# A change to a kernel

A Trainium2 kernel in raw Bass. Each change is traced through the code before it is run; then its result is given, and at the end why.

## The inputs

From the reference program:

~~~python
kernel_name = 'mk_gnn_resnorm_d4_gnn_r16_52db4a'
~~~

The reference program's inputs, by name, type and shape:

~~~text
x: float32 [6250, 64]
src: int32 [200000]
dst: int32 [200000]
edge_attr_32: float32 [200000, 32]
edge_weight: float32 [200000]
L0_gnn_W1: float32 [64, 256]
L0_gnn_al1: float32 [4, 64]
L0_gnn_ar1: float32 [4, 64]
L0_gnn_b1: float32 [4, 64]
L0_gnn_W2: float32 [64, 256]
L0_gnn_al2: float32 [4, 64]
L0_gnn_ar2: float32 [4, 64]
L0_gnn_b2: float32 [4, 64]
L1_gnn_W0: float32 [64, 64]
L1_gnn_b0: float32 [64]
L1_gnn_W1: float32 [64, 64]
L1_gnn_b1: float32 [64]
L1_gnn_W2: float32 [64, 64]
L1_gnn_b2: float32 [64]
L1_gnn_Wf: float32 [256, 64]
L1_gnn_bf: float32 [64]
L3_gnn_W1: float32 [64, 64]
L3_gnn_b1: float32 [64]
L3_gnn_We1: float32 [32, 64]
L3_gnn_be1: float32 [64]
L3_gnn_bias1: float32 [64]
L3_gnn_W2: float32 [64, 64]
L3_gnn_b2: float32 [64]
L3_gnn_We2: float32 [32, 64]
L3_gnn_be2: float32 [64]
L3_gnn_bias2: float32 [64]
L3_gnn_g1: float32 [64]
L3_gnn_beta1: float32 [64]
L3_gnn_g2: float32 [64]
L3_gnn_beta2: float32 [64]
~~~

## The kernel

This version passes the check below. Parts that the changes do not touch are left out, as marked.

~~~python
import numpy as np
import concourse.bass as bass
from concourse import mybir
from contextlib import ExitStack
F32 = mybir.dt.float32
I32 = mybir.dt.int32
F16 = mybir.dt.float16
BF16 = mybir.dt.bfloat16
ALU = mybir.AluOpType
ACT = mybir.ActivationFunctionType
AX = mybir.AxisListType
N = 6250
E = 200000
F = 64
H = 4
ED = 32
P = 128
EC = 1568
EP = P * EC
WN = 10
WG = 5
NG = 5
GN = WN * WG
BN = GN * NG
NT = BN // 2
T = N // NT
B = N // BN
NW = N // WN
NGR = N // GN
CH = 3
CAP = CH * P
WH = H * WN
TW = 3
KEY = 510
KPN = KEY // WN
REC = 5
XC = F + 1 + H
EF = ED + 2
EC3 = CH * EF
AGG = F + 1
QC = 1 + 2 * F
GS = 3
OHS = 5
KILO = 1024
TH = T // 2
NSL = 3
UNIT = 6
LOW = 2048.0
TQ = -(-WG * WH // 32)
EWS = 512.0
XTOP = 14
BK = 16
BLK = P * BK
NBLK = EP // BLK
RING = 3
LEAD = 6
HEAD = 16
STEPS = 8
BQ = 32
PER_BLOCK = STEPS * NGR // NBLK
BIG = 1.0e30
RND = 12582912.0
LN_EPS = 1e-05
BN_EPS = 1e-05
def build(nc, a):
    ctx = ExitStack()
    with ctx:
        def dram(name, shape, dt=F32):
            return nc.dram_tensor(name, shape, dt, kind="Internal").ap()
        def sem(name):
            return ctx.enter_context(nc.semaphore(name))
# ... lines 72 to 85 left out
        SB = 53000
        arena = ctx.enter_context(nc.sbuf_tensor("arena", [P, SB], F32))
        top = [0]
        def at(off, parts, *dims):
            n = int(np.prod(dims))
            assert off + n <= SB, (off, n)
            v = arena[0:parts, off:off + n]
            if len(dims) == 1:
                return v
            names = "abcde"[:len(dims)]
            return v.rearrange(f"p ({' '.join(names)}) -> p {' '.join(names)}",
                               **{names[i]: dims[i] for i in range(1, len(dims))})
        def new(parts, *dims):
            off = top[0]
            top[0] += (int(np.prod(dims)) + 7) // 8 * 8
            return at(off, parts, *dims)
# ... lines 102 to 127 left out
        er_sb = new(NT, T, H)
        wgat = new(AGG, H, AGG)
        vw = new(F, 2, 2 * H)
        gbias = new(NT, H * F)
# ... lines 132 to 146 left out
        top_b = new(P, 2, TQ * BQ)
        top_s = new(TW * WH, 2)
        diag = new(TW * WH, 2, TW * WH)
        gd = new(P, GS, WG * CH, WH)
        grh = new(P, NG, WG * CH, WH)
        gst = new(AGG, NG, H, GN)
        top_o = new(P, 3, WH)
        ov_agg = new(AGG, WH)
        oh_top = top[0]
        col_oh = new(P, OHS, CH, T * WN // 2).bitcast(F16)
# ... lines 157 to 198 left out
        top[0] = over
        agg_sl = new(AGG, NG, H, BN)
        srec = new(NT, 2, H)
        yv = new(NT, NG, 2, H * F)
# ... lines 203 to 245 left out
        def weight_slot(off):
            return at(off, P, NG * T * GN // 2).bitcast(F16).rearrange("p (g l t n) -> p g l t n", g=NG, l=2, n=GN)
        def count_slot(off):
            return at(off, P, NG * T * GN // 2).bitcast(F16).rearrange("p (g t n) -> p g t n", g=NG, n=GN)
# ... lines 250 to 253 left out
        bank = [ctx.enter_context(nc.psum_tensor(f"bank{i}", [P, 512], F32)) for i in range(8)]
        def bc(ap, axis, n):
            v = ap.unsqueeze(axis)
            shape = list(v.shape)
            shape[axis] = n
            return v.to_broadcast(shape)
        S = {}
        def s(name):
            if name not in S:
                S[name] = sem(name)
            return S[name]
        for names in (
# ... lines 266 to 268 left out
            "onehot_made rows_weighted adj_psum adj_evacuated seg_evacuated ov_loaded ov_onehot ov_weighted ov_psum ov_added "
            "ov_stored logits_made exp_made win_psum win_evac "
            "ga_loaded ga_top ga_topt ga_diag ga_topp ga_logits ga_exp ga_psum ga_added "
            "ga_stored gat_psum gat_y gat_tanh gat_h gat_hT gat_hTc gat_v gat_xt "
# ... lines 273 to 291 left out
        def edge_rows(dram_ap, off):
            return dram_ap[bass.ds(off, CAP), :].rearrange("(p c) f -> p (c f)", c=CH)
        def nodes(dram_ap):
            return dram_ap.rearrange("(t p) f -> p t f", p=NT)
        def flat(ap):
            k = len(ap.shape) - 1
            if k == 1:
                return ap
            names = "abcde"[:k]
            return ap.rearrange(f"p {' '.join(names)} -> p ({' '.join(names)})")
        def wait_reg(eng, semaphore, value):
            eng.wait_ge(semaphore, value)
            eng.sem_inc(s(f"passed_{'sp' if eng is nc.sync else 'pool'}"), 1)
        def rounds(eng, count, peel=True):
            if peel:
                yield 0
            with eng.Fori(int(peel), count) as i:
                yield i
        def rounds_to_last(eng, count):
            yield 0
            with eng.Fori(1, count - 1) as i:
                yield i
            yield count - 1
        def range_from_one(eng, count):
            with eng.Fori(1, count) as i:
                yield i
        def batches(eng):
            for i in rounds(eng, B // UNIT):
                for u in range(UNIT):
                    yield i, u
            yield B // UNIT, 0
        def pieces(n):
            return 2 * B if n < 3 else B
        def kept(n):
            return n in (1, 2, 4, 5)
        def way(n):
            return -1 if n % 3 == 1 else 1
        def first_slot(n):
            return (first_slot(n - 1) + way(n - 1) * (pieces(n - 1) - 1)) % NSL if kept(n) else 0
        def slot_of(n, j):
            return (first_slot(n) + way(n) * j) % NSL
        def uses_until(n, slot):
            return sum(1 for m in range(n) for j in range(pieces(m)) if slot_of(m, j) == slot)
        def slot_uses(n, i, piece):
            slot = slot_of(n, piece)
            per = (2 * UNIT if n < 3 else UNIT) // NSL
            uses = i * per + (uses_until(n, slot) + piece // NSL)
            return slot, uses, uses + (1 - sum(1 for m in range(n + 1) if kept(m)))
        def halves(n):
            return (0, 1) if way(n) > 0 else (1, 0)
        def block_of(n, i, u):
            return i * UNIT + u if way(n) > 0 else i * -UNIT + (B - 1 - u)
        def first(b):
            return isinstance(b, int) and b == 0
        PREP = {name: i + 1 for i, name in enumerate(("wgat_cleared", "v_made", "ptr_rows_wanted", "ew_max", "ew_top", "rec_made", "ptr_made", "items_made", "pace_made"))}
# ... lines 347 to 381 left out
        def table_rows():
            return table_d.rearrange("(p t) f -> p t f", p=NT)
        def logit_weights_sync(sp):
            for l in range(2):
                sp.dma_start(wv[:, l, :], a[f"L0_gnn_W{l + 1}"]).then_inc(s("weights_loaded"), 16)
                for i, n in enumerate(("al", "ar")):
                    sp.dma_start(alr[:, 2 * l + i, :], a[f"L0_gnn_{n}{l + 1}"].rearrange("h f -> (h f)").unsqueeze(0).to_broadcast([F, H * F])).then_inc(s("weights_loaded"), 16)
        def gat_weights_sync(sp, layer):
            if layer:
                sp.wait_ge(s("gat_done"), 1)
            else:
                sp.wait_ge(s("prep_step"), PREP["wgat_cleared"])
            sp.dma_start(wgat[0:F, :, 0:F], a[f"L0_gnn_W{layer + 1}"].rearrange("k (h f) -> k h f", h=H)).then_inc(s("wgat_loaded"), 16)
            sp.dma_start(gbias, a[f"L0_gnn_b{layer + 1}"].rearrange("h f -> (h f)").unsqueeze(0).to_broadcast([NT, H * F])).then_inc(s("wgat_loaded"), 16)
        def table_sync(sp, layer):
            sp.wait_ge(s("table_made"), layer + 1)
            sp.dma_start(table_rows(), xt).then_inc(s("table_stored"), 16)
        def offsets(engine, b, g):
            return nc.values_load_multi_w_load_instructions(
                ptr_row[0:1, bass.ds(b * (NG * WG) + g * WG, WG)], engines=(engine,), min_val=0, max_val=EP - CAP,
                skip_runtime_bounds_check_because="a start is a count of edges of at most E = 200000, and E + CAP is below EP")[1]
        def win_sync(sp, layer):
            def records(b, x):
                wait_reg(sp, rec_used[x], b + layer * B)
                if x in ADJ[layer]:
                    wait_reg(sp, adj_used[x], b)
                offs = offsets(mybir.EngineType.SP, b, x)
                for w in range(WG):
                    sp.dma_start(rec_sl[:, x, w, :], edge_rows(rec_d, offs[w])).then_inc(rec_loaded[x], 16)
                    if x in ADJ[layer]:
                        sp.dma_start(ef_sl[:, built_before(layer, x), w, :], edge_rows(a["edge_features"], offs[w])).then_inc(adj_loaded[x], 16)
# ... lines 413 to 415 left out
            for b in rounds_to_last(sp, B):
                for g in range(NG):
                    if g + AHEAD < NG:
                        records(b, g + AHEAD)
                    elif not (isinstance(b, int) and b == B - 1):
                        records(b + 1, g + AHEAD - NG)
                    blocks = sp.value_load(need_row[0:1, bass.ds(b * (NG * WG) + g * WG + WG - 1, 1)], min_val=1, max_val=NBLK)
                    wait_reg(sp, s("msg_ready"), blocks + layer * NBLK)
                    done = b * NG + (NGR * layer + g - NG + 1)
                    if not (isinstance(done, int) and done <= 0):
                        wait_reg(sp, s("win_psum"), done)
                    sp.dma_start(er_sl[:, g, :], er_d[bass.ds(b * BN + g * GN, GN), :].rearrange("n h -> (n h)").unsqueeze(0).to_broadcast([P, GN * H])).then_inc(rows_loaded[g], 16)
# ... lines 428 to 434 left out
                sp.wait_ge(win_stored[g], 16 * B * (layer + 1))
            for i in range(2):
                sp.wait_ge(top_stored[i], 16 * (NG_PAR[i] * B) * (layer + 1))
            for i in range(3):
                sp.wait_ge(adj_stored[i], stage_stores(layer + 1, 0, i))
        NG_PAR = ((NG + 1) // 2, NG // 2)
        ADJ = (tuple(range(0, NG, 2)), tuple(range(1, NG, 2)))
        ADJ_BASE = (0, B * len(ADJ[0]))
        def groups_before(layer, b, i):
            return b * len(ADJ[layer]) + (ADJ_BASE[layer] + i)
        def windows_before(layer, b, n):
            return b * (len(ADJ[layer]) * WG) + (ADJ_BASE[layer] * WG + n)
        def built_before(layer, g):
            return sum(1 for x in ADJ[layer] if x < g)
        def built_through(layer, g):
            return built_before(layer, g + 1) if g >= 0 else built_before(layer, g + 1 + NG) - len(ADJ[layer])
        def per_group(layer):
            return len(ADJ[layer]) * WG // NG
        def cycle(layer):
            return len(ADJ[layer]) * WG
        def steps_of(layer, g):
            return range(per_group(layer) * g, per_group(layer) * (g + 1))
        def owner(layer, n):
            return ADJ[layer][(n % cycle(layer)) // WG], n % WG
        def step_group(layer, x, w):
            return (built_before(layer, x) * WG + w) // per_group(layer)
        def keys_due(layer, g):
            return [x for x in range(NG) if g == (min(x, step_group(layer, x, 0)) if x in ADJ[layer] else x)]
        def records_done(layer, g):
            return [x for x in range(NG) if g == (max(x, step_group(layer, x, WG - 1)) if x in ADJ[layer] else x)]
        def pair(n):
            return ((bank[0], bank[1]), (bank[2], bank[3]), (bank[5], bank[7]))[n % 3]
        seg_sum = bank[4][0:EC3, 0:WG * CH * WN]
        seg_chunks = seg_sum.rearrange("p (w c j) -> p c w j", c=CH, j=WN)
        def group_sums(group):
            return seg_t[:, bass.ds(group * GN, GN)].rearrange("p (w j) -> p w j", j=WN)
        agg_sum = bank[6][0:AGG, 0:WG * WH]
        def none_before(b, n):
            return isinstance(b, int) and b == 0 and n < 0
        def former_group(g):
            return next(x for x in range(g - 1, g - NG - 1, -1) if (x % NG) % GS == g % GS)
        def wait_some(eng, semaphore, value):
            if not (isinstance(value, int) and value <= 0):
                eng.wait_ge(semaphore, value)
        def stage_stores(layer, b, slot):
            return b * 32 + 32 * sum(B for l in range(layer) if slot < len(ADJ[l]))
        LOADS = 16 * WG
        ROWS = 16 * (WG + 1)
        AHEAD = 1
        def adj_window(d, group, node):
            return d[bass.ds(group, 1), :, :, bass.ds(node, WN)].rearrange("a p t n -> p (a t) n")
        def weight_window(group, node, i):
            return adj_w_d[bass.ds(group, 1), :, i // 2, i % 2, :, bass.ds(node, WN)].rearrange("a p t n -> p (a t) n")
        def item(eng, row, k, top_):
            return eng.value_load(items[0:1, bass.ds(k + row * NW, 1)], min_val=0, max_val=top_)
        def adj_overflow_sync(sp):
            count = sp.value_load(n_items, min_val=0, max_val=NW)
            with sp.If(count > 0):
                sp.wait_ge(s("ov_cleared"), 1)
                with sp.Fori(0, NGR) as group:
                    sp.dma_start(adj_k_d[bass.ds(group, 1), :, :, :].rearrange("a p t n -> p (a t n)"), zeros).then_inc(s("ov_zeroed"), 16)
                sp.wait_ge(s("ov_zeroed"), 16 * NGR)
                with sp.Fori(0, count) as k:
                    off = item(sp, 0, k, EP - CAP)
                    group = item(sp, 2, k, NGR - 1)
                    node = item(sp, 3, k, GN - WN)
                    sp.dma_start(rec_sl[:, 0, 0, :], edge_rows(rec_d, off)).then_inc(s("ov_loaded"), 16)
                    sp.dma_start(ef_sl[:, 0, 0, :], edge_rows(a["edge_features"], off)).then_inc(s("ov_loaded"), 16)
                    for i in range(4):
                        sp.dma_start(ov_w[:, i // 2, i % 2], weight_window(group, node, i)).then_inc(s("ov_loaded"), 16)
                    for d, o in ((adj_c_d, ov_c), (adj_k_d, ov_k)):
                        sp.dma_start(o.rearrange("p (t n) -> p t n", n=WN), adj_window(d, group, node)).then_inc(s("ov_loaded"), 16)
                    sp.wait_ge(s("ov_added"), k + 1)
# ... lines 508 to 512 left out
        def agg_window(node):
            return agg_d[:, :, bass.ds(node, WN)]
        def win_overflow_sync(sp, layer):
            count = sp.value_load(n_items, min_val=0, max_val=NW)
            with sp.If(count > 0):
                with sp.Fori(0, count) as k:
                    off = item(sp, 0, k, EP - CAP)
                    win = item(sp, 1, k, NW - 1)
                    node = win * WN
                    tops = max_d[:, bass.ds(win * WH, WH)]
                    sp.dma_start(rec_sl[:, 0, 0, :], edge_rows(rec_d, off)).then_inc(s("ga_loaded"), 16)
                    sp.dma_start(rows_sl[:, 0, 0].rearrange("p c x -> p (c x)"), edge_rows(msg_d, off)).then_inc(s("ga_loaded"), 16)
                    sp.dma_start(er_sl[:, 0, 0:WN * H], er_d[bass.ds(node, WN), :].rearrange("n h -> (n h)").unsqueeze(0).to_broadcast([P, WN * H])).then_inc(s("ga_loaded"), 16)
                    sp.dma_start(top_o[:, 0, :], tops.to_broadcast([P, WH])).then_inc(s("ga_loaded"), 16)
                    sp.dma_start(ov_agg.rearrange("p (h n) -> p h n", h=H), agg_window(node)).then_inc(s("ga_loaded"), 16)
                    sp.wait_ge(s("ga_added"), ga_base(sp, layer) + k + 1)
# ... lines 529 to 531 left out
        def ga_base(eng, layer):
            return eng.value_load(n_items, min_val=0, max_val=NW) if layer else 0
        def gat_banks(u):
            return ((bank[0], bank[1]), (bank[2], bank[3]), (bank[6], bank[7]))[u % 3]
        def gat_sync(sp, layer):
            for i in rounds(sp, B // NG, layer == 0):
                for u in range(NG):
                    sp.wait_ge(agg_used[u], i + layer * (B // NG))
                    sp.dma_start(agg_sl[:, u], agg_d[:, :, bass.ds(i * (NG * BN) + u * BN, BN)]).then_inc(agg_loaded[u], 16)
# ... lines 541 to 556 left out
        CONV_W = 16 * (6 + 4 + 1 + 12 + 6)
        def extra_sync(sp, n):
            count = sp.value_load(n_items, min_val=0, max_val=NW)
            with sp.If(count > 0):
                sp.wait_ge(s("cv_done"), n + 1)
                with sp.Fori(0, B) as b:
                    sp.dma_start(c_slots[0], adj_k_d[bass.ds(b * NG, NG), :, :, :].rearrange("g p t n -> p g t n")).then_inc(s("ex_loaded"), 16)
                    wait_reg(sp, s("ex_psum"), b + ((n - 3) * B + 1))
                if kept(n):
                    again = [block_of(n, 0, j) for j in range(NSL) if slot_of(n, j) == 0][0]
                    sp.dma_start(c_slots[0], adj_c_d[again * NG:(again + 1) * NG, :, :, :].rearrange("g p t n -> p g t n")).then_inc(s("ex_again"), 16)
        def conv_sync(sp, n):
            for i, u in batches(sp):
                b = block_of(n, i, u)
                for at_, half in enumerate(halves(n) if n < 3 else (0,)):
                    piece = u * (2 if n < 3 else 1) + at_
                    if kept(n) and first(i) and piece < NSL:
                        continue
                    slot, uses, loads = slot_uses(n, i, piece)
                    if not (isinstance(uses, int) and uses == 0):
                        wait_reg(sp, cv_used[slot], uses)
                    if n < 3:
                        if n == 0 and slot == 2 and first(i):
                            sp.wait_ge(s("pn_copied"), B)
                        for g in range(NG):
                            sp.dma_start(flat(w_slots[slot][:, g]), adj_w_d[bass.ds(b * NG + g, 1), :, half, :, :, :].rearrange("g p l t n -> p (g l t n)")).then_inc(cv_loaded[slot], 16)
                    else:
                        if n == 3 and slot == 2 and first(i):
                            sp.wait_ge(s("low_free"), 1)
                        for g in range(NG):
# ... lines 587 to 626 left out
        def blocks_pool(pool, layer):
            g_ = nc.gpsimd
            uses_before = [layer * len(range(i, NBLK, RING)) for i in range(RING)]
            def store(j, i, uses):
                wait_reg(pool, gathered[i], uses * (16 * BK) + 16 * BK)
                g_.dma_start(msg_d[bass.ds(j * BLK, BLK), :].rearrange("(p k) f -> p (k f)", k=BK), ring[:, i]).then_inc(msg_stored[i], 16)
            def ready(i, uses):
                wait_reg(pool, msg_stored[i], uses * 16 + 16)
                pool.sem_inc(s("msg_ready"), 1)
            def block(j, i, uses, former):
                if not isinstance(j, int) or j >= RING or layer:
                    place = pool.value_load(pace_row[0:1, layer, bass.ds(j, 1)], min_val=1, max_val=HEAD + 2 * NGR * STEPS + PER_BLOCK)
                else:
# ... lines 640 to 642 left out
                for k in range(BK):
                    if place is not None and k % 2 == 0:
                        wait_reg(pool, s("dve_step"), place + k * PER_BLOCK // BK)
                    g_.indirect_dma_start(ring[:, i, k * XC:(k + 1) * XC], None, table_d, bass.IndirectOffsetOnAxis(
                        ap=idx_cur[:, i, k:k + 1], axis=0)).then_inc(gathered[i], 16)
                    if former is not None and k == BK // 8:
                        store(j - 1, (i - 1) % RING, former)
                    if former is not None and k == BK // 2:
                        ready((i - 1) % RING, former)
            def former_uses(it, i):
                return it + uses_before[(i - 1) % RING] - (1 if i == 0 else 0)
# ... lines 654 to 658 left out
            for it in (rounds(pool, NBLK // RING) if layer else range_from_one(pool, NBLK // RING)):
                for i in range(RING):
                    block(it * RING + i, i, it + uses_before[i], None if first(it) and i == 0 else former_uses(it, i))
            it = NBLK // RING
            for i in range(NBLK % RING):
# ... lines 664 to 668 left out
        def _(pool):
            consts_pool(pool)
            pool.wait_ge(s("prep_step"), PREP["rec_made"])
            for layer in range(2):
                blocks_pool(pool, layer)
        v = nc.vector
        def power_of_two(d, out, value):
            v.tensor_scalar(out.bitcast(I32), value.bitcast(I32), 0x7F800000, None, ALU.bitwise_and)
            d.drain()
        def over_power(out, power, log):
            v.tensor_scalar(out.bitcast(I32), power.bitcast(I32), -1.0, float((log + 254) << 23), ALU.mult, ALU.add)
# ... lines 680 to 724 left out
        def ptr_vector(d):
            d.wait_ge(s("heads_loaded"), 16)
            d.wait_ge(s("consts_made"), 2)
            v.tensor_copy(heads_f, heads.bitcast(I32))
            d.drain()
            for c in range(5):
                v.tensor_scalar(junk, heads_f, thr[:, c:c + 1], None, ALU.is_lt, ALU.add, accum_out=cnt[:, c:c + 1])
                d.drain()
            v.tensor_scalar(cnt, cnt, -1.0, 0.0, ALU.add, ALU.max)
            d.drain()
            v.tensor_copy(rowi, cnt).then_inc(s("prep_step"), 1)
# ... lines 736 to 808 left out
        def own_chunks_vector(d):
            d.wait_ge(s("consts_made"), 1)
            for c in range(CH):
                v.tensor_reduce(own_chunk[:, c:c + 1], ident[0:EC3, c * EF:(c + 1) * EF], AX.X, ALU.add)
        def logit_weights_vector(d):
            v.memset(wgat, 0.0)
            d.drain()
            v.memset(wgat[F:AGG, :, F:AGG], 1.0)
            d.drain().then_inc(s("prep_step"), 1)
            d.wait_ge(s("weights_loaded"), 16 * 6)
# ... lines 819 to 826 left out
        def table0_vector(d):
            d.wait_ge(s("x_loaded"), 16)
            v.tensor_copy(xt[:, :, 0:F], x_sb)
            v.memset(xt[:, :, F:F + 1], 1.0)
            d.wait_ge(s("el_psum"), 1)
            e = bank[7][0:NT, 0:T * 2 * H].rearrange("p (t k) -> p t k", k=2 * H)
            v.tensor_copy(xt[:, :, F + 1:XC], e[:, :, 0:H])
            v.tensor_copy(er_sb, e[:, :, H:2 * H])
            d.drain().then_inc(s("table_made"), 1)
        def one_hots(d, slot, rec, key, c):
            v.tensor_scalar(col_oh[:, slot, c, :], iota_key, key, None, ALU.is_equal)
            v.tensor_scalar(row_oh[:, slot, c, 2, :], iota_lo, rec[:, c * REC + 1:c * REC + 2], None, ALU.is_equal)
        def keys(d, par, recs, wn, nw):
            r = recs.rearrange("p w (c r) -> p w c r", r=REC)
            n = nw * CH
            v.scalar_tensor_tensor(ckey[:, par, 0:n].rearrange("p (w c) -> p w c", c=CH), bc(wn, 2, CH), -float(KPN), r[:, :, :, 0], ALU.mult, ALU.add)
            v.tensor_tensor(cdl[:, 0:n].rearrange("p (w c) -> p w c", c=CH), r[:, :, :, 4], bc(wn, 2, CH), ALU.subtract)
            d.drain()
            v.tensor_tensor(coh[:, par, 0:n, :], bc(cdl[:, 0:n], 2, WN), bc(iota_wn, 1, n), ALU.is_equal)
        def paced(d, step):
            drained = d.drain()
            if step:
                drained.then_inc(s("dve_step"), step)
# ... lines 850 to 869 left out
        def tops(d, out):
            v.transpose(top_q, top_e)
            d.drain()
            v.tensor_reduce(top_p, top_q.rearrange("p (c i) -> p c i", i=BQ), AX.X, ALU.max)
            d.drain()
            for q in range(P // BQ):
                v.tensor_copy(top_r[:, q, :], top_p[q * BQ:(q + 1) * BQ, :])
            d.drain()
            for q in range(P // BQ):
                v.tensor_reduce(top_m[q * BQ:(q + 1) * BQ, :], top_r.rearrange("p q c -> p c q"), AX.X, ALU.max)
            d.drain()
            v.transpose(out.rearrange("p (c i) -> p c i", i=BQ), bc(top_m, 2, BQ))
        def diagonals(d, nw, topt):
            for i in range(-(-nw // TW)):
                k = min(TW, nw - i * TW) * WH
                v.tensor_reduce(top_s[0:k, i:i + 1], topt[0:k, i * P:(i + 1) * P], AX.X, ALU.max)
            d.drain()
            for i in range(-(-nw // TW)):
                k = min(TW, nw - i * TW) * WH
                v.tensor_scalar(diag[0:k, i, 0:k], ident[0:k, 0:k], top_s[0:k, i:i + 1], None, ALU.mult)
            d.drain()
        def weight_parts(d, parts, total):
            whole = total.rearrange("p (h t n) -> p h t n", h=2, n=WN)
            for h in range(2):
                v.tensor_scalar(parts[:, h, 0], whole[:, h], 1.0 / LOW, None, ALU.mult)
            d.drain()
            for h in range(2):
                v.scalar_tensor_tensor(parts[:, h, 1], parts[:, h, 0], -LOW, whole[:, h], ALU.mult, ALU.add)
# ... lines 898 to 915 left out
            def adjacency(b, n):
                g, w = owner(layer, n)
                wait_some(d, s("adj_psum"), windows_before(layer, b, n - (OHS - 1)))
                for c in range(CH):
                    one_hots(d, n % OHS, rec_sl[:, g, w, :], ckey[:, g, w * CH + c:w * CH + c + 1], c)
                d.drain().then_inc(s("onehot_made"), 1)
# ... lines 922 to 992 left out
        def win_overflow_vector(d, layer):
            count = d.value_load(n_items, min_val=0, max_val=NW)
            with d.If(count > 0):
                with d.Fori(0, count) as k:
# ... lines 997 to 1015 left out
                    d.wait_ge(s("ga_psum"), kk + 1)
                    v.tensor_tensor(ov_agg, ov_agg, bank[6][0:AGG, 0:WH], ALU.add)
                    d.drain().then_inc(s("ga_added"), 1)
        def gat_vector(d, layer):
            base = layer * B
            def normalise(n, u):
                ypair = gat_banks(u)
                d.wait_ge(s("gat_psum"), n + 1)
                for half in range(2):
                    y = ypair[half][0:NT, 0:H * AGG].rearrange("p (h f) -> p h f", h=H)
                    v.tensor_scalar(srec[:, half, :], y[:, :, F], 1e-30, None, ALU.max)
                d.drain().then_inc(agg_used[u], 1)
                v.reciprocal(flat(srec), flat(srec))
                d.drain()
                for half in range(2):
                    y = ypair[half][0:NT, 0:H * AGG].rearrange("p (h f) -> p h f", h=H)
                    v.tensor_tensor(yv[:, u, half, :].rearrange("p (h f) -> p h f", h=H), y[:, :, 0:F], bc(srec[:, half, :], 2, F), ALU.mult)
                d.drain()
                v.tensor_tensor(yv[:, u], yv[:, u], bc(gbias, 1, 2), ALU.add)
                d.drain().then_inc(s("gat_y"), 1)
            def heads_sum(u, src):
                two = src[:, u, :, 0:2 * F]
                v.tensor_tensor(two, two, src[:, u, :, 2 * F:4 * F], ALU.add)
                d.drain()
                v.tensor_tensor(hm[:, u], two[:, :, 0:F], two[:, :, F:2 * F], ALU.add)
                d.drain()
            def mean(n, u, t0):
                d.wait_ge(s("gat_tanh"), n + 1)
                heads_sum(u, yt)
                d.sem_inc(s("gat_h"), 1)
                v.tensor_scalar(xt[:, bass.ds(t0, 2), 0:F], hm[:, u], 1.0 / H, None, ALU.mult)
            def logits_parts(n, t0):
                d.wait_ge(s("gat_v"), n + 1)
                e = bank[5][0:NT, 0:4 * H].rearrange("p (t k) -> p t k", k=2 * H)
                v.tensor_copy(xt[:, bass.ds(t0, 2), F + 1:XC], e[:, :, 0:H])
                v.tensor_copy(er_sb[:, bass.ds(t0, 2), :], e[:, :, H:2 * H])
                d.drain().then_inc(s("gat_xt"), 1)
            for i in rounds(d, B // NG):
                for u in range(NG):
                    n = i * NG + u
                    normalise(n + base, u)
                    if layer == 1:
# ... lines 1058 to 1063 left out
                        continue
                    if not (first(i) and u < 1):
                        mean(n - 1, (u - 1) % NG, n * 2 - 2)
                    if not (first(i) and u < 2):
                        logits_parts(n - 2, n * 2 - 4)
            if layer == 0:
# ... lines 1070 to 1092 left out
        def per_node_weights_vector(d):
            d.wait_ge(s("conv_w"), CONV_W)
            v.memset(we[0:ED, 0:1], 0.0)
            v.memset(we[ED:EF, :], 0.0)
            d.drain()
            v.tensor_copy(we[ED:EF, 0:1], ident[ED:EF, EF - 1:EF])
            v.tensor_tensor(we[ED:ED + 1, 1:QC], bsum[ED:ED + 1, 0, :], bsum[ED:ED + 1, 1, :], ALU.add)
            d.drain().then_inc(s("we_made"), 1)
# ... lines 1101 to 1137 left out
        def parts_vector(d, n, x_in):
            top_scale(d, n, x_in)
            up = scl[0:NT, n, 0:1]
            for h in halves(n):
                t = slice(h * TH, (h + 1) * TH)
                v.tensor_scalar(x_one[:, t, 0:F], x_in[:, t, :], up, None, ALU.mult)
                d.drain()
                v.scalar_tensor_tensor(x_one[:, t, F:2 * F], x_in[:, t, :], up, x_one[:, t, 0:F], ALU.mult, ALU.subtract)
                d.drain().then_inc(s("x_hl"), 1)
        def ones_of(n):
            return x_alt if n == 3 else x_one
        LN_BLOCKS = 2
# ... lines 1150 to 1174 left out
        def extra_vector(d, n):
            count = d.value_load(n_items, min_val=0, max_val=NW)
            with d.If(count > 0):
                with d.Fori(0, B) as b:
                    k = b + (n - 3) * B
                    d.wait_ge(s("ex_psum"), k + 1)
                    v.tensor_scalar(extra[:, bass.ds(b * BN, BN)], bank[6][:, 0:BN], scl[:, n, 1:2], float(KILO), ALU.mult, ALU.mult).then_inc(s("ex_done"), 1)
                d.drain()
        def conv_vector(d, n, x_in, x_out):
# ... lines 1184 to 1237 left out
            for i, u in batches(d):
# ... lines 1239 to 1243 left out
                d.drain().then_inc(s("cv_self"), 1)
                if not (first(i) and u == 0):
                    former = block_of(n, i, u) - way(n)
                    post(former, 1 - u % 2, k - 1)
# ... lines 1248 to 1346 left out
        def prep_tensor(pe):
            pe.wait_ge(s("consts_made"), 1)
            pe.wait_ge(s("prep_step"), PREP["ew_max"])
            mm(bank[6][0:1, 0:P], lhsT=ews[:, 3:4], rhs=ident, start=True, stop=True).then_inc(s("top_xt"), 1)
            pe.wait_ge(s("prep_step"), PREP["ew_top"])
            mm(bank[6][:, 256:257], lhsT=ones[0:1, :], rhs=ews[0:1, 2:3], start=True, stop=True).then_inc(s("top_xb"), 1)
            pe.wait_ge(s("xT_loaded"), 16)
            pe.wait_ge(s("prep_step"), PREP["v_made"])
            for t in range(T):
                last = mm(bank[7][0:NT, t * 2 * H:(t + 1) * 2 * H], lhsT=xT_sb[:, t * NT:(t + 1) * NT], rhs=vw[:, 0, :], start=True, stop=True)
            last.then_inc(s("el_psum"), 1)
        def seg_mms(out, ef_slot, w, oh):
            return mm(out, lhsT=ef_sl[:, ef_slot, w, :], rhs=flat(oh), start=True, stop=True)
        def adj_window_mms(slot, wb, cb):
            for c in range(CH):
                for i in range(2):
                    mm(wb, lhsT=row_oh[:, slot, c, i, :], rhs=col_oh[:, slot, c, :], start=(c == 0 and i == 0), stop=(c == CH - 1 and i == 1))
            for c in range(CH):
                last = mm(cb, lhsT=row_oh[:, slot, c, 2, :], rhs=col_oh[:, slot, c, :], start=(c == 0), stop=(c == CH - 1))
            return last
        def top_mms(nw):
            for i in range(-(-nw // TW)):
                k = min(TW, nw - i * TW) * WH
                last = mm(bank[5][0:k, i * P:(i + 1) * P], lhsT=top_e[:, i * TW * WH:i * TW * WH + k], rhs=ident, start=True, stop=True)
            return last
        def diag_mms(nw):
            for i in range(-(-nw // TW)):
                k = min(TW, nw - i * TW) * WH
                last = mm(bank[5][:, 2 * P + i * TW * WH:2 * P + i * TW * WH + k], lhsT=ones[0:k, :], rhs=diag[0:k, i, 0:k], start=True, stop=True)
            return last
        def agg_mms(out, g, w):
            for c in range(CH):
                last = mm(out, lhsT=rows_sl[:, g, w, c, 0:AGG], rhs=grh[:, g, w * CH + c, :], start=(c == 0), stop=(c == CH - 1))
            return last
        def win_tensor(pe, layer):
            ng = NG * B * layer
            def aggregate(b, g):
                n = b * NG + (ng + g)
                pe.wait_ge(s("exp_made"), n + 1)
                wait_some(pe, s("win_evac"), n)
                for w in range(WG):
                    last = agg_mms(agg_sum[:, w * WH:(w + 1) * WH], g, w)
                last.then_inc(s("win_psum"), 1)
            def adjacency(b, n):
                g, w = owner(layer, n)
                i = built_before(layer, g)
                if w == WG - 1:
                    pe.wait_ge(adj_loaded[g], b * (16 * WG) + 16 * WG)
                pe.wait_ge(s("adj_evacuated"), windows_before(layer, b, max(0, n - 2)))
                pe.wait_ge(s("rows_weighted"), windows_before(layer, b, n + 1))
                wb, cb = pair(n)
                if w == WG - 1:
                    for k in range(WG):
                        last = seg_mms(seg_sum[:, k * CH * WN:(k + 1) * CH * WN], i, k, coh[:, g, k * CH:(k + 1) * CH, :])
                    last.then_inc(adj_used[g], 1)
                adj_window_mms(n % OHS, wb[:, 0:T * WN], cb[:, 0:T * WN]).then_inc(s("adj_psum"), 1)
            for b in rounds(pe, B):
                for g in range(NG):
                    todo = list(steps_of(layer, g))
                    for n in todo:
                        adjacency(b, n)
                    aggregate(b, g)
            pe.wait_ge(s("adj_evacuated"), windows_before(layer, B, 0))
        def adj_overflow_tensor(pe):
            pe.wait_ge(s("adj_evacuated"), NW)
            pe.wait_ge(s("cnt_evacuated"), NW)
            pe.wait_ge(s("seg_evacuated"), NGR)
            count = pe.value_load(n_items, min_val=0, max_val=NW)
            with pe.If(count > 0):
                with pe.Fori(0, count) as k:
                    pe.wait_ge(s("ov_loaded"), k * 128 + 128)
                    pe.wait_ge(s("ov_weighted"), k + 1)
                    seg_mms(seg_sum[:, 0:CH * WN], 0, 0, coh[:, 0, 0:CH, :])
                    adj_window_mms(0, bank[0][:, 0:T * WN], bank[1][:, 0:T * WN]).then_inc(s("ov_psum"), 1)
        def win_overflow_tensor(pe, layer):
            pe.wait_ge(s("win_evac"), NGR * (layer + 1))
            count = pe.value_load(n_items, min_val=0, max_val=NW)
            with pe.If(count > 0):
                with pe.Fori(0, count) as k:
                    kk = ga_base(pe, layer) + k
                    pe.wait_ge(s("ga_top"), kk + 1)
                    top_mms(1).then_inc(s("ga_topt"), 1)
                    pe.wait_ge(s("ga_diag"), kk + 1)
                    diag_mms(1).then_inc(s("ga_topp"), 1)
                    pe.wait_ge(s("ga_exp"), kk + 1)
                    agg_mms(bank[6][0:AGG, 0:WH], 0, 0).then_inc(s("ga_psum"), 1)
        def gat_tensor(pe, layer):
            pe.wait_ge(s("wgat_loaded"), 32 * (layer + 1))
            base = layer * B
            def transposes(n, u):
                pe.wait_ge(s("gat_h"), n + 1)
                wait_some(pe, s("gat_hTc"), n)
                for half in range(2):
                    last = mm(bank[4][0:F, half * NT:(half + 1) * NT], lhsT=hm[:, u, half, :], rhs=ident[0:NT, 0:NT], start=True, stop=True)
                last.then_inc(s("gat_hT"), 1)
            def logits_parts(n):
                pe.wait_ge(s("gat_hTc"), n + 1)
                wait_some(pe, s("gat_xt"), n)
                for half in range(2):
                    last = mm(bank[5][0:NT, half * 2 * H:(half + 1) * 2 * H], lhsT=hT[:, half * NT:(half + 1) * NT], rhs=vw[:, 1, :], start=True, stop=True)
                last.then_inc(s("gat_v"), 1)
            def heads(i, u):
                pe.wait_ge(agg_loaded[u], i * 16 + 16 * (layer * (B // NG) + 1))
                wait_some(pe, s("gat_y"), i * NG + (u + base - 1))
                for half in range(2):
                    for h in range(H):
                        last = mm(gat_banks(u)[half][0:NT, h * AGG:(h + 1) * AGG], lhsT=agg_sl[:, u, h, half * NT:(half + 1) * NT], rhs=wgat[:, h, :], start=True, stop=True)
                last.then_inc(s("gat_psum"), 1)
            heads(0, 0)
            if layer == 1:
                pe.wait_ge(s("we_here"), 16 * (CH - 1))
            for i in rounds_to_last(pe, B // NG):
                for u in range(NG):
                    n = i * NG + u
                    if u + 1 < NG:
                        heads(i, u + 1)
                    elif not (isinstance(i, int) and i == B // NG - 1):
                        heads(i + 1, 0)
                    if layer == 1:
                        per_node_tensor(pe, n)
                        continue
                    if not (first(i) and u < 2):
                        logits_parts(n - 2)
                    if not (first(i) and u < 1):
                        transposes(n - 1, (u - 1) % NG)
            if layer == 0:
# ... lines 1473 to 1475 left out
        def per_node_tensor(pe, b):
            pe.wait_ge(s("pn_copied"), b + 1)
            pe.wait_ge(s("pn_evac"), b)
            for half in range(2):
                last = mm(bank[5][0:NT, half * QC:(half + 1) * QC], lhsT=segb[:, half * NT:(half + 1) * NT], rhs=we, start=True, stop=True)
            last.then_inc(s("pn_psum"), 1)
        def by_group(out):
            return out.rearrange("p (g n) -> p g n", n=GN)
        def weighted_mms(out, n, slot, half, t):
            first_, tile = half == halves(n)[0] and t == 0, half * TH + t
            mm(by_group(out), lhsT=x_one[:, tile, :], rhs=w_slots[slot][0:NT, :, 0, t, :], start=first_, stop=False)
            return mm(by_group(out), lhsT=x_two[:, tile, :], rhs=w_slots[slot][0:NT, :, 1, t, :], start=False, stop=False)
        def count_mms(out, n, slot, t, stop=False):
            return mm(by_group(out), lhsT=ones_of(n)[:, t, :], rhs=c_slots[slot][0:NT, :, t, :], start=t == 0, stop=stop)
        def top_scale_tensor(pe, n):
            if n in (3, 4):
                return
            k = n if n < 3 else 3
            pe.wait_ge(s("top_x"), 2 * k + 1)
            mm(bank[6][0:1, 0:NT], lhsT=xmax[0:NT, 0:1], rhs=ident[0:NT, 0:NT], start=True, stop=True).then_inc(s("top_xt"), 1)
            pe.wait_ge(s("top_x"), 2 * k + 2)
            mm(bank[6][:, 256:257], lhsT=ones[0:1, :], rhs=xmax[0:1, 1:2], start=True, stop=True).then_inc(s("top_xb"), 1)
# ... lines 1498 to 1511 left out
        def conv_tensor(pe, n):
            two = n == 0
            def product(k):
                pe.wait_ge(s("cv_aggc"), k + 1)
                pe.wait_ge(s("cv_ev"), k)
                for half in range(2):
                    last = mm(bank[2][0:NT, half * F:(half + 1) * F], lhsT=aggs[:, half * NT:(half + 1) * NT],
                              rhs=wconv[:, n, :] if n < 3 else wcc[:, n - 3, :], start=True, stop=True)
                last.then_inc(s("cv_y"), 1)
            def transposes(par, k):
                pe.wait_ge(s("cv_ev"), k + 1)
                for i in range(2 if two else 1):
                    for half in range(2):
                        last = mm(bank[3 + i][0:F, half * NT:(half + 1) * NT], lhsT=xd[:, par, half, :] if i else yc[:, half, :], rhs=ident[0:NT, 0:NT], start=True, stop=True)
                last.then_inc(s("cv_yT"), 1)
            def final(k):
                pe.wait_ge(s("cv_yTc"), k + 1)
                for half in range(2):
                    for i in range(2 if two else 1):
                        last = mm(bank[5][0:NT, half * F:(half + 1) * F], lhsT=yT[:, i, half * NT:(half + 1) * NT], rhs=wf[:, 0 if i else n + 1, :],
                                  start=(i == 0), stop=(not two or i == 1))
                last.then_inc(s("cv_f"), 1)
            def own_rows(par, k):
                pe.wait_ge(s("cv_self"), k + 1)
                for half in range(2):
                    last = mm(bank[par][:, half * NT:(half + 1) * NT], lhsT=xd_hl[:, par, half, :], rhs=(own_w if n < 3 else own_c)[:, 0:NT], start=False, stop=half == 1)
                last.then_inc(s("cv_psum"), 1)
            for i, u in batches(pe):
# ... lines 1540 to 1542 left out
                out = bank[par][:, 0:BN]
                start = first(i) and u == 0
                if n < 3:
                    for at_, half in enumerate(halves(n)):
# ... lines 1547 to 1562 left out
                else:
                    slot, uses, loads = slot_uses(n, i, u)
                    pe.wait_ge(cv_loaded[slot], loads * (16 * NG))
                    for t in range(T):
                        if start and t in (0, TH):
                            pe.wait_ge(s("x_hl"), 2 * n + (1 if t == 0 else 2))
                        last = count_mms(out, n, slot, t)
                        if t == TH and not start:
                            product(k - 1)
                    last.then_inc(cv_used[slot], 1)
# ... lines 1573 to 1578 left out
        def batch_norm_tensor(pe, l):
            for i in range(2):
                pe.wait_ge(s("bn_sum"), 2 * l + i + 1)
                mm(bank[6][0:NT, 0:F], lhsT=ones[0:NT, 0:NT], rhs=stat[:, 0, :], start=True, stop=True).then_inc(s("bn_mean"), 1)
        @block.tensor
        def _(pe):
# ... lines 1585 to 1592 left out
            for n in range(6):
# ... lines 1594 to 1597 left out
                if n >= 4:
                    batch_norm_tensor(pe, n - 4)
        act_ = nc.scalar.activation
        def weigh_rows(slot, rec):
            for c in range(CH):
                for i in range(2):
                    last = act_(row_oh[:, slot, c, i, :], row_oh[:, slot, c, 2, :], ACT.Copy, scale=rec[:, c * REC + 2 + i:c * REC + 3 + i])
            return last
        def win_scalar(act, layer):
            ng = NG * B * layer
            def weigh(b, n):
                g, w = owner(layer, n)
                act.wait_ge(s("onehot_made"), windows_before(layer, b, n + 1))
                weigh_rows(n % OHS, rec_sl[:, g, w, :]).then_inc(s("rows_weighted"), 1)
            def evacuate(b, n):
                if none_before(b, n):
                    return
                g, w = owner(layer, n)
                slot = built_before(layer, g)
                wb, cb = pair(n % cycle(layer))
                if w == 0:
                    act.wait_ge(adj_stored[slot], stage_stores(layer, b, slot))
                act.wait_ge(s("adj_psum"), windows_before(layer, b, n + 1))
                act_(stage_c[:, slot, :, w * WN:(w + 1) * WN], cb[:, 0:T * WN].rearrange("p (t n) -> p t n", n=WN), ACT.Copy).then_inc(s("cnt_evacuated"), 1)
                if w == WG - 1:
                    act_(group_sums((b if n >= 0 else b - 1) * NG + g), seg_chunks[:, 0], ACT.Copy, scale=own_chunk[:, 0:1])
                act_(stage_w[:, slot, :, 0, :, w * WN:(w + 1) * WN], wb[:, 0:T * WN].rearrange("p (h t n) -> p h t n", h=2, n=WN), ACT.Copy, scale=1.0 / LOW).then_inc(s("hi_evacuated"), 1)
            def store(b, n):
                if none_before(b, n) or n % WG != WG - 1:
                    return
                g, w = owner(layer, n)
                slot = built_before(layer, g)
                group = (b if n >= 0 else b - 1) * NG + g
                act.wait_ge(s("cnt_evacuated"), windows_before(layer, b, n + 1))
                act.dma_start(adj_c_d[bass.ds(group, 1), :, :, :].rearrange("a p t n -> p (a t n)"), flat(stage_c[:, slot])).then_inc(adj_stored[slot], 16)
                act.wait_ge(s("adj_evacuated"), windows_before(layer, b, n + 1))
                act.dma_start(adj_w_d[bass.ds(group, 1), :, :, :, :, :].rearrange("a p h l t n -> p (a h l t n)"), flat(stage_w[:, slot])).then_inc(adj_stored[slot], 16)
            def finish(b, g):
                group = b * NG + g
                act.wait_ge(win_stored[g], b * 16 + 16 * B * layer)
                act.wait_ge(s("win_psum"), group + (ng + 1))
                act_(gst[:, g].rearrange("p h (w j) -> p w h j", j=WN), agg_sum.rearrange("p (w h j) -> p w h j", w=WG, h=H), ACT.Copy).then_inc(s("win_evac"), 1)
                act.wait_ge(s("win_evac"), group + (ng + 1))
                act.dma_start(agg_d[:, :, bass.ds(group * GN, GN)], gst[:, g]).then_inc(win_stored[g], 16)
            act.wait_ge(s("items_back"), 32)
            for b in rounds(act, B):
                for g in range(NG):
                    todo = list(steps_of(layer, g))
                    for n in todo:
                        weigh(b, n)
                    evacuate(b, todo[0] - 1)
                    if not (first(b) and g == 0):
                        finish(b if g else b - 1, (g - 1) % NG)
                    evacuate(b, todo[0])
                    act.wait_ge(s("logits_made"), b * NG + (ng + g + 1))
                    wait_some(act, s("win_psum"), b * NG + (ng + g - NG + 1))
                    act_(flat(grh[:, g]), flat(gd[:, g % GS]), ACT.Exp).then_inc(s("exp_made"), 1)
                    act.dma_start(max_d[:, bass.ds((b * NG + g) * (WG * WH), WG * WH)], top_b[0:1, g % 2, 0:WG * WH]).then_inc(top_stored[g % 2], 16)
                    for n in todo[1:-1]:
                        evacuate(b, n)
                    for n in todo:
                        store(b, n - len(todo))
            evacuate(B - 1, cycle(layer) - 1)
            for n in range(cycle(layer) - per_group(layer), cycle(layer)):
                store(B - 1, n)
            finish(B - 1, NG - 1)
        def adj_overflow_scalar(act):
            count = act.value_load(n_items, min_val=0, max_val=NW)
            with act.If(count > 0):
                with act.Fori(0, count) as k:
                    act.wait_ge(s("ov_onehot"), k + 1)
                    weigh_rows(0, rec_sl[:, 0, 0, :]).then_inc(s("ov_weighted"), 1)
        def win_overflow_scalar(act, layer):
            count = act.value_load(n_items, min_val=0, max_val=NW)
            with act.If(count > 0):
                with act.Fori(0, count) as k:
                    kk = ga_base(act, layer) + k
                    act.wait_ge(s("ga_logits"), kk + 1)
                    act_(top_o[:, 2, :], top_o[:, 2, :], ACT.Exp)
                    act_(grh[:, 0, 0:CH, :], gd[:, 0, 0:CH, :], ACT.Exp).then_inc(s("ga_exp"), 1)
        def gat_scalar(act):
            def transposed(n):
                act.wait_ge(s("gat_hT"), n + 1)
                act_(hT, bank[4][0:F, 0:BN], ACT.Copy, scale=1.0 / H).then_inc(s("gat_hTc"), 1)
            for i in rounds(act, B // NG):
                for u in range(NG):
                    n = i * NG + u
                    act.wait_ge(s("gat_y"), n + 1)
                    act_(flat(yt[:, u]), flat(yv[:, u]), ACT.Tanh).then_inc(s("gat_tanh"), 1)
                    if not (first(i) and u < 1):
                        transposed(n - 1)
            transposed(B - 1)
        std_count = [0]
        def std_scalar(act):
            std_count[0] += 1
            act.wait_ge(s("ln_var"), std_count[0])
            act_(colm[:, 2, :], colm[:, 1, :], ACT.Sqrt).then_inc(s("ln_std"), 1)
        def per_node_scalar(act):
            act.wait_ge(s("we_made"), 1)
            for c in range(1, CH):
                act.dma_start(we[c * EF:(c + 1) * EF, :], we[0:EF, :]).then_inc(s("we_here"), 16)
            for b in rounds(act, B):
                act.wait_ge(s("pn_psum"), b)
                act_(segb, seg_t[:, bass.ds(b * BN, BN)], ACT.Copy).then_inc(s("pn_copied"), 1)
        def std_block(act, b, n):
            t2 = bass.ds(b * 2, 2)
            act.wait_ge(s("ln_var"), b + (LN_BLOCKS + (n - 2) * B + 1))
            act_(colm[:, 2, t2], colm[:, 1, t2], ACT.Sqrt).then_inc(s("ln_std"), 1)
        def identity_conv_scalar(act, n):
            for i, u in batches(act):
                if not (first(i) and u == 0):
                    std_block(act, i * UNIT + u - 1, n)
            std_block(act, B - 1, n)
        def conv_scalar(act, n):
            def sums(par, k):
                act.wait_ge(s("cv_psum"), k + 1)
                act.wait_ge(s("cv_y"), k)
                act_(aggs, bank[par][:, 0:BN], ACT.Copy, scale=scl[:, n, 1:2]).then_inc(s("cv_aggc"), 1)
            for at_, h in enumerate(halves(n)):
                act.wait_ge(s("x_hl"), 2 * n + at_ + 1)
                t = slice(h * TH, (h + 1) * TH)
                act_(x_two[:, t, :], x_one[:, t, :], ACT.Copy, scale=1.0 / LOW).then_inc(s("x_low"), 1)
            def transposed(k):
                act.wait_ge(s("cv_yT"), k + 1)
                act.wait_ge(s("cv_f"), k)
                for i in range(2 if n == 0 else 1):
                    last = act_(yT[:, i, :], bank[3 + i][0:F, 0:BN], ACT.Copy)
                last.then_inc(s("cv_yTc"), 1)
            for i, u in batches(act):
                k = i * UNIT + u + n * B
                if not (first(i) and u == 0):
                    sums(1 - u % 2, k - 1)
                    transposed(k - 1)
# ... lines 1731 to 1737 left out
        def _(act):
# ... lines 1739 to 1752 left out
            for n in range(6):
# ... lines 1754 to 1758 left out
                if n >= 4:
                    act.wait_ge(s("bn_var"), n - 3)
                    act_(stat[:, 3, :], stat[:, 2, :], ACT.Sqrt).then_inc(s("bn_std"), 1)
            std_scalar(act)
_OUT = ((N, F), "float32")
def kernel(**inputs):
# ... lines 1765 to 1777 left out
    def blocks(v):
        return np.ascontiguousarray(v.reshape(NBLK, P, BK).transpose(1, 0, 2)).reshape(P, EC)
# ... lines 1780 to 1787 left out
    for k, v in g.items():
        arrays[f"in_{k}"] = v
        aps[k] = nc.dram_tensor(f"in_{k}", v.shape, mybir.dt.from_np(v.dtype), kind="ExternalInput").ap()
    aps["out"] = nc.dram_tensor("out_0", _OUT[0], F32, kind="ExternalOutput").ap()
# ... lines 1792 to 1795 left out
~~~

## The check

Each version is built for the chip and then run in the instruction-level simulator with its race detector on. The run must end, and the outputs must be finite and agree with the reference within bounds. A version can fail by a data race, a semaphore race, a deadlock, NaN or inf, wrong values, a read of memory that it has not written, or a refusal by the build. The simulator fills memory that was never written with NaN and refuses most reads of bytes that still belong to an earlier tile.

## Change 1, to the kernel above

~~~diff
--- before.py
+++ after.py
@@ -468,7 +468,7 @@
         seg_chunks = seg_sum.rearrange("p (w c j) -> p c w j", c=CH, j=WN)
         def group_sums(group):
             return seg_t[:, bass.ds(group * GN, GN)].rearrange("p (w j) -> p w j", j=WN)
-        agg_sum = bank[6][0:AGG, 0:WG * WH]
+        agg_sums = [bank[6][0:AGG, 0:WG * WH], bank[6][0:AGG, WG * WH:2 * WG * WH], bank[4][0:AGG, 160:160 + WG * WH]]
         def none_before(b, n):
             return isinstance(b, int) and b == 0 and n < 0
         def former_group(g):
@@ -1383,9 +1383,9 @@
             def aggregate(b, g):
                 n = b * NG + (ng + g)
                 pe.wait_ge(s("exp_made"), n + 1)
-                wait_some(pe, s("win_evac"), n)
+                wait_some(pe, s("win_evac"), n - 1)
                 for w in range(WG):
-                    last = agg_mms(agg_sum[:, w * WH:(w + 1) * WH], g, w)
+                    last = agg_mms(agg_sums[g % 3][:, w * WH:(w + 1) * WH], g, w)
                 last.then_inc(s("win_psum"), 1)
             def adjacency(b, n):
                 g, w = owner(layer, n)
@@ -1636,7 +1636,7 @@
                 group = b * NG + g
                 act.wait_ge(win_stored[g], b * 16 + 16 * B * layer)
                 act.wait_ge(s("win_psum"), group + (ng + 1))
-                act_(gst[:, g].rearrange("p h (w j) -> p w h j", j=WN), agg_sum.rearrange("p (w h j) -> p w h j", w=WG, h=H), ACT.Copy).then_inc(s("win_evac"), 1)
+                act_(gst[:, g].rearrange("p h (w j) -> p w h j", j=WN), agg_sums[g % 3].rearrange("p (w h j) -> p w h j", w=WG, h=H), ACT.Copy).then_inc(s("win_evac"), 1)
                 act.wait_ge(s("win_evac"), group + (ng + 1))
                 act.dma_start(agg_d[:, :, bass.ds(group * GN, GN)], gst[:, g]).then_inc(win_stored[g], 16)
             act.wait_ge(s("items_back"), 32)
@@ -1646,8 +1646,6 @@
                     for n in todo:
                         weigh(b, n)
                     evacuate(b, todo[0] - 1)
-                    if not (first(b) and g == 0):
-                        finish(b if g else b - 1, (g - 1) % NG)
                     evacuate(b, todo[0])
                     act.wait_ge(s("logits_made"), b * NG + (ng + g + 1))
                     wait_some(act, s("win_psum"), b * NG + (ng + g - NG + 1))
@@ -1655,6 +1653,8 @@
                     act.dma_start(max_d[:, bass.ds((b * NG + g) * (WG * WH), WG * WH)], top_b[0:1, g % 2, 0:WG * WH]).then_inc(top_stored[g % 2], 16)
                     for n in todo[1:-1]:
                         evacuate(b, n)
+                    if not (first(b) and g == 0):
+                        finish(b if g else b - 1, (g - 1) % NG)
                     for n in todo:
                         store(b, n - len(todo))
             evacuate(B - 1, cycle(layer) - 1)
~~~

### Trace

1. The hunks, in order.
- Hunk 1 replaces `agg_sum` by three regions: bank 6 columns 0:200, bank 6 columns 200:400, bank 4 columns 160:360 (`WG * WH` = 5 × 40 = 200, partitions 0:65).
- Hunk 2, `aggregate`: the `win_evac` wait drops from `n` to `n - 1`, and the output becomes `agg_sums[g % 3]`.
- Hunk 3, `finish`: it reads `agg_sums[g % 3]`.
- Hunks 4 and 5 move `finish` of the previous group from before the `Exp` to after the `Exp` and the `evacuate` calls of `todo[1:-1]`.

2. Shapes and indices. Columns 400 and 360 lie within 512. `seg_sum = bank[4][0:EC3, 0:WG * CH * WN]` covers columns 0:150 on partitions 0:102, so the bytes are disjoint from 160:360 but the bank and quadrants 0 to 2 are shared. For g = 0..4 the regions are bank 6 low, bank 6 high, bank 4, bank 6 low, bank 6 high; the next b starts again at bank 6 low. Writer and reader both index by g, so they agree. Each window's group opens with `start=(c == 0)` and closes before the next, so the written bits give no wrong sum.

3. What ordered the bank before? `aggregate` for n waited `win_evac` ≥ n, which `finish(n-1)` raises on its copy: `act_(gst[:, g]..., ACT.Copy).then_inc(s("win_evac"), 1)`. Now it waits `exp_made` ≥ n + 1 and `win_evac` ≥ n − 1, which covers only `finish(n-2)`. Same-byte reuse is at distance 3 (g = 0 to 3, 1 to 4), 2 (g = 3 to the next g = 0: n = 3, n = 5, wait `win_evac` ≥ 4 covers `finish(3)`; likewise g = 4 to the next g = 1) or, in bank 4, 5 (g = 2 to the next g = 2). Byte overlap is closed by that wait.

4. Can `finish(n-1)` read bank 6 while `aggregate(n)` writes bank 6? Layer 0, b = 0, g = 1: `per_group` = 15 // 5 = 3, `todo` = 3, 4, 5. ScalarE issues weigh(3..5), evacuate(2), evacuate(3), `Exp` raising `exp_made` to 2, evacuate(4), then `finish(0, 0)`, reading columns 0:200. TensorE issues adjacency(3..5), then `aggregate(0, 1)`: it waits `exp_made` ≥ 2, `wait_some` skips the value 0, and 15 matmuls write columns 200:400.
- TensorE after the copy? Adjacency(5) waits `rows_weighted` ≥ 6 and `adj_evacuated` ≥ 3, window 2's evacuation. All the printed ScalarE work behind these precedes `finish`. No TensorE wait up to `aggregate(0, 1)` names `win_evac` ≥ 1.
- The copy after the matmuls? `finish` waits `win_psum` ≥ 1, aggregate 0 only; evacuate(4) waits `adj_psum` ≥ 5, raised before `aggregate(0, 1)`.
Neither order exists. The Trainium skill, "PSUM — Partial Sum Buffer", states that a TensorE write and a ScalarE read on one bank and quadrant collide even at disjoint columns, raising an error and giving readers wrong data. The pair recurs at g = 4 (reads low, writes high) and at g = 0 of the next b (reads high, writes low), through b = 24 and in layer 1, where `todo` has 2 entries and `finish` follows the `Exp` and its DMA issue directly.

5. Bank 4. `aggregate` for g = 2 follows adjacency(6..8). The ScalarE read of `seg_chunks[:, 0]` happens in evacuate(4), before the `Exp` of g = 2, so that read is closed by `exp_made` ≥ 3. The other direction: `finish(0, 2)` reads bank 4 during ScalarE's g = 3 turn, after evacuate(10), which waits `adj_psum` ≥ 11, after the `seg_mms` of adjacency(9); the write precedes the read. But evacuate(9) raises the evacuation of window 9, whose other chunks of `seg_chunks` are not read by the printed ScalarE lines; `win_vector` is left out there and not guessed at. The `seg_mms` of adjacency(14) follow `aggregate` of g = 3 and wait `rows_weighted` ≥ 15, from weighs issued after `finish(0, 2)`; `aggregate` g = 4 is later still.

6. Deadlock? `finish(n-1)` needs `win_psum` ≥ n, so aggregate(n−1), which needs `exp_made` ≥ n and `win_evac` ≥ n − 2, both from earlier ScalarE turns. Moving `finish` later only removes waits ahead of the `Exp`. The tail `finish(B - 1, NG - 1)` remains, so `win_evac` still reaches 125 per layer for `win_overflow_tensor`. No cycle appears in the printed lines.

7. SBUF. `grh[:, g]` stays guarded by `win_psum` ≥ n − 4 before the `Exp`; `gst[:, g]` by `win_stored[g]`. The name `agg_sum` has no other printed use.

8. Weighing. The build accepts the operands, and the bytes are right if read cleanly. The missing order of step 4 holds on every schedule, first at b = 0, g = 1 of layer 0, and stands above the possible bank 4 conflict with the unseen VectorE reads. The forecast is a PSUM bank conflict on bank 6 between the copy in `finish` and the matmuls of `aggregate`.

Verdict before the run: it fails with a data race (chance of passing: 8 in 100).

### Result

The version failed with a data race.

~~~text
PsumBankConflict: PSUM bank conflict (core 0): PE WRITE(bank6) and the earlier Activation READ(bank6) both use PSUM bank 6, partitions 0-31, and nothing orders them: the earlier instruction is Activation instruction #53 and engine PE is only synchronized with Activation instructions through #48.
Prior Instruction I-24041 : ACT Activation wait:S[win_psum]>=1 out=[dt.float32@arena_set+32248:[[53000, 65], [10, 5], [50, 4], [1, 10]]] in=[dt.float32@bank6_set:[[512, 65], [1, 200]], 0, 1, 0] func=ActivationFunctionType.Copy  update:S[win_evac]++1
Current Instruction I-14969 :  PE Matmult wait:S[exp_made]>=2 out=[dt.float32@bank6_set+200:[[512, 65], [1, 40]]] in=[dt.float32@arena_set+29848:[[53000, 128], [1, 40]], dt.float32@arena_set+19515:[[53000, 128], [1, 65]]] start_tensor_calc=True stop_tensor_calc=False tile_size=(128, 128) tile_position=(0, 0) 
~~~

## Why change 1 failed

Another version passed the same check. Against the failing version:

~~~diff
--- before.py
+++ after.py
@@ -468,7 +468,7 @@
         seg_chunks = seg_sum.rearrange("p (w c j) -> p c w j", c=CH, j=WN)
         def group_sums(group):
             return seg_t[:, bass.ds(group * GN, GN)].rearrange("p (w j) -> p w j", j=WN)
-        agg_sums = [bank[6][0:AGG, 0:WG * WH], bank[6][0:AGG, WG * WH:2 * WG * WH], bank[4][0:AGG, 160:160 + WG * WH]]
+        agg_sum = bank[6][0:AGG, 0:WG * WH]
         def none_before(b, n):
             return isinstance(b, int) and b == 0 and n < 0
         def former_group(g):
@@ -1383,9 +1383,9 @@
             def aggregate(b, g):
                 n = b * NG + (ng + g)
                 pe.wait_ge(s("exp_made"), n + 1)
-                wait_some(pe, s("win_evac"), n - 1)
+                wait_some(pe, s("win_evac"), n)
                 for w in range(WG):
-                    last = agg_mms(agg_sums[g % 3][:, w * WH:(w + 1) * WH], g, w)
+                    last = agg_mms(agg_sum[:, w * WH:(w + 1) * WH], g, w)
                 last.then_inc(s("win_psum"), 1)
             def adjacency(b, n):
                 g, w = owner(layer, n)
@@ -1636,7 +1636,7 @@
                 group = b * NG + g
                 act.wait_ge(win_stored[g], b * 16 + 16 * B * layer)
                 act.wait_ge(s("win_psum"), group + (ng + 1))
-                act_(gst[:, g].rearrange("p h (w j) -> p w h j", j=WN), agg_sums[g % 3].rearrange("p (w h j) -> p w h j", w=WG, h=H), ACT.Copy).then_inc(s("win_evac"), 1)
+                act_(gst[:, g].rearrange("p h (w j) -> p w h j", j=WN), agg_sum.rearrange("p (w h j) -> p w h j", w=WG, h=H), ACT.Copy).then_inc(s("win_evac"), 1)
                 act.wait_ge(s("win_evac"), group + (ng + 1))
                 act.dma_start(agg_d[:, :, bass.ds(group * GN, GN)], gst[:, g]).then_inc(win_stored[g], 16)
             act.wait_ge(s("items_back"), 32)
@@ -1646,15 +1646,14 @@
                     for n in todo:
                         weigh(b, n)
                     evacuate(b, todo[0] - 1)
-                    evacuate(b, todo[0])
                     act.wait_ge(s("logits_made"), b * NG + (ng + g + 1))
                     wait_some(act, s("win_psum"), b * NG + (ng + g - NG + 1))
                     act_(flat(grh[:, g]), flat(gd[:, g % GS]), ACT.Exp).then_inc(s("exp_made"), 1)
-                    act.dma_start(max_d[:, bass.ds((b * NG + g) * (WG * WH), WG * WH)], top_b[0:1, g % 2, 0:WG * WH]).then_inc(top_stored[g % 2], 16)
-                    for n in todo[1:-1]:
-                        evacuate(b, n)
                     if not (first(b) and g == 0):
                         finish(b if g else b - 1, (g - 1) % NG)
+                    act.dma_start(max_d[:, bass.ds((b * NG + g) * (WG * WH), WG * WH)], top_b[0:1, g % 2, 0:WG * WH]).then_inc(top_stored[g % 2], 16)
+                    for n in todo[:-1]:
+                        evacuate(b, n)
                     for n in todo:
                         store(b, n - len(todo))
             evacuate(B - 1, cycle(layer) - 1)
~~~

The message names the copy in `finish(0, 0)`, reading bank 6 columns 0:200 after `win_psum` ≥ 1, and the first matmul of `aggregate(0, 1)`, writing columns 200:240. With n = 1, `wait_some(pe, s("win_evac"), n - 1)` is skipped at value 0, leaving `exp_made` ≥ 2. `finish` now follows the `Exp`, so that wait cannot cover the copy: TensorE is synchronized through Activation #48 (likely the `Exp`), and the copy is #53. In the passing kernel the wait on `win_evac` ≥ n ordered this pair.

The rule, from the Trainium skill's "PSUM — Partial Sum Buffer" and in agreement with the message: two engines must be ordered per bank and quadrant, even at disjoint columns. `agg_sums[0]` and `agg_sums[1]` share bank 6.

The repair restores `wait_some(pe, s("win_evac"), n)`, met by the increment on the copy itself, which cures the fault. It still issues `finish` after the `Exp`, so this wait is what orders the pair. Returning to `agg_sum` also ends the aggregate's use of bank 4.

On a chip, the same page says an overlap raises `PSUM_COLLISION` and gives the reader wrong data; whether these two overlap in time is not run.

The trace in hindsight. Step 4 decided it: it named the pair of the message, at b = 0, g = 1, with the waits `win_psum` ≥ 1 and `exp_made` ≥ 2. Step 4 leaned on `adj_evacuated`, whose increment is not printed; the message settles that it gives TensorE no order after the copy. Step 5 left open a second conflict on bank 4 with reads of `seg_chunks` in the left-out `win_vector`, and traced layer 0 only. The run stopped on bank 6, so that conflict is not run; the passing version cannot have it, since `agg_sum` lies in bank 6 alone. Step 6 is likewise not run past the stop.

To carry over. When a change rotates a PSUM result over several regions and loosens the evacuation wait, list the bank and quadrants of each region, not only its columns. For each consecutive reader and writer on one bank, find the semaphore value that orders them after any reordering.
